# A change to a kernel

A Trainium2 kernel in Tile for eight cores. Each change is traced through the code before it is run; then its result is given, and at the end why.

## The inputs

From the reference program:

~~~python
kernel_name = 'mk_conv_seq_d2_conv_nchw256_r2_7018dc'
~~~

The reference program's inputs, by name, type and shape, before any split over the cores:

~~~text
x: bfloat16 [4, 128, 32, 32]
L0_conv_W_in1: bfloat16 [512, 128]
L0_conv_conv_w1: bfloat16 [256, 4]
L0_conv_conv_b1: bfloat16 [256]
L0_conv_W_x1: bfloat16 [40, 256]
L0_conv_W_dt1: bfloat16 [256, 8]
L0_conv_b_dt1: bfloat16 [256]
L0_conv_A_log1: bfloat16 [256, 16]
L0_conv_D_skip1: bfloat16 [256]
L0_conv_W_out1: bfloat16 [128, 256]
L0_conv_W_in2: bfloat16 [512, 128]
L0_conv_conv_w2: bfloat16 [256, 4]
L0_conv_conv_b2: bfloat16 [256]
L0_conv_W_x2: bfloat16 [40, 256]
L0_conv_W_dt2: bfloat16 [256, 8]
L0_conv_b_dt2: bfloat16 [256]
L0_conv_A_log2: bfloat16 [256, 16]
L0_conv_D_skip2: bfloat16 [256]
L0_conv_W_out2: bfloat16 [128, 256]
L1_conv_gamma0: bfloat16 [128]
L1_conv_beta0: bfloat16 [128]
L1_conv_w0: bfloat16 [128, 128, 3, 3]
L1_conv_gamma1: bfloat16 [128]
L1_conv_beta1: bfloat16 [128]
L1_conv_w1: bfloat16 [128, 128, 3, 3]
~~~

## The kernel

This version passes the check below.

~~~python
import numpy as np
import ml_dtypes
import concourse.bass as bass
import concourse.tile as tile
from concourse import mybir
from concourse.masks import make_identity
BF = mybir.dt.bfloat16
F32 = mybir.dt.float32
ACT = mybir.ActivationFunctionType
ALU = mybir.AluOpType
G8 = [list(range(8))]
CORES = ("core_a", "core_b", "hbm")
def input_shard_spec():
    return {"x": (None, CORES, None, None)}
def kernel(tc, ins, outs):
    nc = tc.nc
    out = outs[0]
    PSUM = bass.MemoryType.PSUM
    bfnp = ml_dtypes.bfloat16
    rows = np.arange(128)
    mx_np = np.zeros((128, 2, 16, 16), np.float32)
    for r in range(128):
        mx_np[r, (r // 16) % 2, r % 16, :] = 1.0
    mx_np = mx_np.astype(bfnp)
    cm_np = np.zeros((128, 8), np.float32)
    cm_np[rows, rows // 16] = 1.0
    cm_np = cm_np.astype(bfnp)
    gm_np = np.zeros((128, 2, 4, 4, 4), np.float32)
    for lb in range(4):
        gm_np[rows, 0, lb, rows // 32, lb] = 1.0 / 4096.0
        gm_np[rows, 1, lb, rows // 32, lb] = -1.0 / 4096.0
    gm_np = gm_np.reshape(128, 128)
    hm_np = np.zeros((8, 128, 2), np.float32)
    for r in range(8):
        hm_np[r, :, 0] = 0.0 if r % 2 == 0 else 1.0
        hm_np[r, :, 1] = 1.0 if r % 2 == 0 else 0.0
    mx_d = nc.inline_tensor(mx_np.reshape(128, 512), name="mx_c")
    cm_d = nc.inline_tensor(cm_np, name="cm_c")
    gm_d = nc.inline_tensor(gm_np, name="gm_c")
    hm_d = nc.inline_tensor(hm_np, name="hm_c")
    with (
        tc.tile_pool(name="cst", bufs=1) as cst,
        tc.tile_pool(name="wk", bufs=1) as wk,
        tc.tile_pool(name="dr", bufs=1, space=bass.MemoryType.DRAM) as dr,
    ):
        pid_act = nc.scalar.partition_id()
        pid_dve = nc.vector.partition_id()
        ident = cst.tile([128, 128], BF, name="ident")
        make_identity(nc, ident[:])
        xtok = wk.tile([128, 4, 128], BF, name="xtok")
        win = [cst.tile([128, 4, 128], BF, name=f"win{m}") for m in range(2)]
        cw = [cst.tile([128, 2, 4], BF, name=f"cw{m}") for m in range(2)]
        cb = [cst.tile([128, 2], BF, name=f"cb{m}") for m in range(2)]
        wx = [cst.tile([40, 256], BF, name=f"wx{m}") for m in range(2)]
        wdt = [cst.tile([128, 2, 8], BF, name=f"wdt{m}") for m in range(2)]
        bdt = [cst.tile([128, 256], BF, name=f"bdt{m}") for m in range(2)]
        alog = [cst.tile([128, 2, 16], BF, name=f"alog{m}") for m in range(2)]
        dsk = [cst.tile([128, 2], BF, name=f"dsk{m}") for m in range(2)]
        wout = [cst.tile([128, 256], BF, name=f"wout{m}") for m in range(2)]
        cwt = [cst.tile([128, 1152], BF, name=f"cwt{i}") for i in range(2)]
        mx = cst.tile([128, 2, 256], BF, name="mx")
        cmk = cst.tile([128, 8], BF, name="cmk")
        gm = cst.tile([128, 2, 4, 16], F32, name="gm")
        hm = cst.tile([128, 2], F32, name="hm")
        gb = cst.tile([128, 4], BF, name="gb")
        def W(n, m):
            return ins[f"L0_conv_{n}{m + 1}"]
        nc.sync.dma_start(out=xtok[:], in_=ins["x"][:, :, :, :].rearrange("b c (t r) w -> (c t) b (r w)", t=8))
        for m in range(2):
            nc.sync.dma_start(out=cw[m][:], in_=W("conv_w", m)[:, :].rearrange("(p k) j -> p k j", k=2))
            nc.sync.dma_start(out=win[m][:].rearrange("p (h k) c -> p h k c", h=2), in_=W("W_in", m)[:, :].rearrange("(h p k) c -> p h k c", h=2, k=2))
            nc.gpsimd.dma_start(out=alog[m][:], in_=W("A_log", m)[:, :].rearrange("(p k) n -> p k n", k=2))
        for m in range(2):
            nc.sync.dma_start(out=wx[m][:], in_=W("W_x", m)[:, :])
            nc.sync.dma_start(out=wdt[m][:], in_=W("W_dt", m)[:, :].rearrange("(p k) r -> p k r", k=2))
            nc.gpsimd.dma_start(out=cb[m][:], in_=W("conv_b", m)[:].rearrange("(p k) -> p k", k=2))
        for m in range(2):
            nc.gpsimd.memset(bdt[m][:], 0.0)
            nc.sync.dma_start(out=bdt[m][0:1, :], in_=W("b_dt", m)[:].unsqueeze(0))
        nc.sync.dma_start(out=mx[:], in_=mx_d[:, :].rearrange("p (a f) -> p a f", a=2))
        nc.sync.dma_start(out=cmk[:], in_=cm_d[:, :])
        for m in range(2):
            nc.sync.dma_start(out=dsk[m][:], in_=W("D_skip", m)[:].rearrange("(p k) -> p k", k=2))
        for m in range(2):
            nc.sync.dma_start(out=wout[m][:], in_=W("W_out", m)[:, :])
        par = cst.tile([128, 2, 2, 2], F32, name="par")
        aexp = cst.tile([128, 2, 32], F32, name="aexp")
        arep = cst.tile([128, 2, 2, 8, 16], BF, name="arep")
        abc = cst.tile([128, 2, 256], BF, name="abc")
        cwf = cst.tile([128, 2, 8], F32, name="cwf")
        gbf = cst.tile([128, 4], F32, name="gbf")
        onesE = cst.tile([128, 128], F32, name="onesE")
        one1 = cst.tile([128, 128], BF, name="one1")
        xT = wk.tile([128, 560], BF, name="xT")
        xS = wk.tile([128, 4, 128], BF, name="xS")
        xP = wk.tile([128, 4, 2, 8, 8], BF, name="xP")
        xcY = wk.tile([128, 2, 2, 4, 2, 8, 8], BF, name="xcY")
        perm = cst.tile([128, 2, 8, 8], BF, name="perm")
        wcT = cst.tile([128, 2, 2, 4, 128], BF, name="wcT")
        wzT = cst.tile([128, 2, 2, 128], BF, name="wzT")
        wxT = cst.tile([128, 2, 2, 40], BF, name="wxT")
        wxC = cst.tile([128, 2, 2, 8, 16], BF, name="wxC")
        wdtT = cst.tile([8, 2, 2, 128], BF, name="wdtT")
        wdd = cst.tile([128, 2, 2, 2, 128], BF, name="wdd")
        woT = cst.tile([128, 2, 2, 128], BF, name="woT")
        diagD = cst.tile([128, 2, 2, 128], BF, name="diagD")
        diagC = wk.tile([128, 2, 2, 4, 128], BF, name="diagC")
        sgn = cst.tile([128, 2, 1152], BF, name="sgn")
        esum = cst.tile([128, 2], F32, name="esum")
        ejk = cst.tile([128, 128], F32, name="ejk")
        cT = cst.tile([128, 2, 9, 128], BF, name="cT")
        eb = cst.tile([128, 2], F32, name="eb")
        enE = cst.tile([128, 1], F32, name="enE")
        gam1 = cst.tile([128, 1], F32, name="gam1")
        xc = wk.tile([128, 2, 2, 512], BF, name="xc")
        zs = wk.tile([128, 2, 4, 256], BF, name="zs")
        dt = wk.tile([128, 2, 4, 256], BF, name="dt")
        uT = wk.tile([128, 2, 4, 256], BF, name="uT")
        bcT = wk.tile([128, 2, 4, 32], BF, name="bcT")
        bc2 = wk.tile([128, 2, 4, 16], F32, name="bc2")
        cbs = wk.tile([128, 2, 4], F32, name="cbs")
        dcb = wk.tile([128, 2, 4, 128], BF, name="dcb")
        bm = wk.tile([128, 2, 2, 256], BF, name="bm")
        zz = wk.tile([128, 2048], BF, name="zz")
        BM8 = {}
        BD = [dr.tile([1, 128, 2048], BF, name=f"bd{m}") for m in range(2)]
        cm = wk.tile([128, 2, 8, 4, 2, 4, 8], BF, name="cm")
        xs = wk.tile([128, 4, 128], BF, name="xs")
        st = wk.tile([128, 4, 2], F32, name="st")
        sqj = wk.tile([128, 128], F32, name="sqj")
        big = wk.tile([128, 4736], BF, name="big")
        s128 = wk.tile([128, 3], F32, name="s128")
        sall = wk.tile([128, 9, 4], F32, name="sall")
        fall = [wk.tile([128, 8, 256], BF, name=f"fall{i}") for i in range(2)]
        xpad = wk.tile([128, 36, 34], BF, name="xpad")
        ypad = wk.tile([128, 18, 34], BF, name="ypad")
        hmx = cst.tile([128, 2, 2, 32], BF, name="hmx")
        sm = cst.tile([128, 12], F32, name="sm")
        ep0 = cst.tile([16, 3], F32, name="ep0")
        mhalf = cst.tile([128, 1], F32, name="mhalf")
        s16 = cst.tile([16, 3], F32, name="s16")
        bns = cst.tile([128, 2, 6], F32, name="bns")
        sv = cst.tile([128, 4], F32, name="sv")
        sg = cst.tile([128, 4], F32, name="sg")
        hx = cst.tile([128, 2, 2, 32], BF, name="hx")
        hy = cst.tile([128, 2, 32], BF, name="hy")
        res = wk.tile([128, 512], BF, name="res")
        fo = wk.tile([128, 2, 256], BF, name="fo")
        dm = wk.tile([128, 512], BF, name="dm")
        AE = [wk.tile([128, 4, 512], BF, name=f"ae{m}") for m in range(2)]
        man = tc.manual_schedule()
        man.__enter__()
        nc.vector.memset(dm[:], 0.0)
        nc.scalar.activation(ejk[:, 0:1], dm[:, 0:1], ACT.Exp)
        nc.gpsimd.memset(xT[:, 0:48], 0.0)
        nc.gpsimd.memset(one1[:], 0.0)
        nc.gpsimd.memset(one1[0:1, :], 1.0)
        nc.vector.memset(zz[:], 0.0)
        for m in range(2):
            nc.sync.dma_start(out=cm[:, m, :, :, :, :, :].rearrange("p a b c d e -> p (a b c d e)"), in_=zz[:])
            nc.sync.dma_start(out=BD[m][0, :, :], in_=zz[:])
        nc.sync.dma_start(out=gm[:].rearrange("p a b c -> p (a b c)"), in_=gm_d[:, :])
        for i, nm in enumerate(["gamma0", "beta0", "gamma1", "beta1"]):
            nc.sync.dma_start(out=gb[:, i : i + 1], in_=ins["L1_conv_" + nm][:].unsqueeze(1))
        scp = tc.alloc_tile_pool(name="scp", bufs=1)
        AT = {}
        DD = {}
        MODE = ["S", "P"]
        def aload(m, lb, t0=0, t1=8):
            a = scp.tile([128, 8, 512], BF, name=f"a{m}", tag=f"a{m}", bufs=3)
            AT[m, lb] = a
            nc.sync.dma_start(
                out=a[:, t0:t1, :].rearrange("p t f -> p (t f)"),
                in_=DD[m][lb, :, 2 * t0 : 2 * t1, :].rearrange("s a d -> s (a d)").unsqueeze(1).broadcast_to([8, 16, (t1 - t0) * 512]),
            )
        def amul(eng, m, lb, t0, t1):
            a = AT[m, lb][:, t0:t1, :].rearrange("p t (q d) -> p (t q) d", q=2)
            eng.tensor_tensor(a, a, abc[:, m, :].unsqueeze(1).broadcast_to([128, 2 * (t1 - t0), 256]), op=ALU.mult)
        def aexpo(m, lb, t0, t1):
            a = AT[m, lb][:, t0:t1, :]
            nc.scalar.activation(a, a, ACT.Exp)
        def bload(m, lb):
            b8 = scp.tile([128, 8, 256], BF, name=f"bm8{m}", tag=f"bm8{m}", bufs=2)
            BM8[m, lb] = b8
            nc.sync.dma_start(out=b8[:].rearrange("p t f -> p (t f)"), in_=BD[m][0, :, :])
        def bwrite(m, lb):
            bdv = BD[m][:]
            nc.sync.dma_start(
                out=bass.AP(tensor=bdv.tensor, offset=bdv.offset, ap=[[2048 + 16, 128], [1, 16]]),
                in_=bcT[:, m, lb, 0:16],
            )
        def bmask(eng, m, lb):
            eng.tensor_tensor(
                bm[:, m, :, :].rearrange("p a (s n) -> p a s n", n=16),
                bcT[:, m, lb, 0:16].unsqueeze(1).unsqueeze(1).broadcast_to([128, 2, 16, 16]),
                mx[:].rearrange("p a (s n) -> p a s n", n=16),
                op=ALU.mult,
            )
        with tc.tile_pool(name="pf", bufs=1, space=PSUM) as pf:
            def warm(n):
                wu = pf.tile([128, 512], F32, name="wu", tag="x", bufs=4)
                for _ in range(n):
                    nc.tensor.matmul(wu[:], dm[:, 0:128], dm[:], start=True, stop=True)
            def px(m, k):
                p = pf.tile([128, 512], F32, name="px", tag="x", bufs=4)
                for j in range(4):
                    nc.tensor.matmul(p[:], wcT[:, m, k, j, :], xT[:, j * 16 : j * 16 + 512], start=(j == 0), stop=(j == 3))
                nc.scalar.activation(xc[:, m, k, :], p[:], ACT.Silu, bias=par[:, m, 0, k : k + 1])
            def diagc(m):
                nc.vector.tensor_copy(cwf[:, m, :], cw[m][:].rearrange("p k j -> p (k j)"))
                for k in range(2):
                    for j in range(4):
                        if m == 0 and k == 1:
                            nc.scalar.activation(diagC[:, m, k, j, :], ident[:], ACT.Copy, scale=cwf[:, m, k * 4 + j : k * 4 + j + 1])
                        else:
                            nc.vector.tensor_scalar(diagC[:, m, k, j, :], ident[:], cwf[:, m, k * 4 + j : k * 4 + j + 1], None, op0=ALU.mult)
            def pw(m, k):
                p = pf.tile([128, 512], F32, name="pw", tag="w", bufs=2)
                nc.tensor.matmul(p[:], win[m][:, k, :], diagC[:, m, k, :, :].rearrange("p j c -> p (j c)"), start=True, stop=True)
                w = wcT[:, m, k, :, :].rearrange("p j c -> p (j c)")
                if m == 0:
                    nc.scalar.activation(w, p[:], ACT.Copy)
                else:
                    nc.vector.tensor_copy(w, p[:])
            def wdt_t(m):
                ptd = pf.tile([8, 2, 128], BF, name="ptd", tag="tr", bufs=2)
                for k in range(2):
                    nc.tensor.transpose(ptd[:, k, :], wdt[m][:, k, :], ident[:])
                nc.vector.tensor_copy(wdtT[:, m, :, :], ptd[:])
            def wx_t(m):
                ptx = pf.tile([128, 2, 40], BF, name="ptx", tag="tr", bufs=2)
                for k in range(2):
                    nc.tensor.transpose(ptx[:, k, :], wx[m][:, k:256:2], ident[0:40, 0:40])
                nc.vector.tensor_copy(wxT[:, m, :, :], ptx[:])
                nc.vector.tensor_copy(wxC[:, m, :, :, :], wxT[:, m, :, 24:40].unsqueeze(2).broadcast_to([128, 2, 8, 16]))
            def pdd(m):
                p = pf.tile([128, 512], F32, name="pdd", tag="w", bufs=2)
                for k in range(2):
                    nc.tensor.matmul(p[:, k * 256 : (k + 1) * 256], wx[m][0:8, k:256:2], wdtT[:, m, :, :].rearrange("r k d -> r (k d)"), start=True, stop=True)
                nc.vector.tensor_copy(wdd[:, m, :, :, :].rearrange("p a b d -> p (a b d)"), p[:])
            def a_rep(m):
                nc.gpsimd.tensor_scalar(
                    arep[:, m, :, :, :],
                    aexp[:, m, :].rearrange("p (k n) -> p k n", k=2).unsqueeze(2).broadcast_to([128, 2, 8, 16]),
                    -1.0,
                    None,
                    op0=ALU.mult,
                )
            def a_t(m):
                pta = pf.tile([128, 2, 128], BF, name="pta", tag="tr", bufs=2)
                for k in range(2):
                    nc.tensor.transpose(pta[:, k, :], arep[:, m, k, :, :].rearrange("p s n -> p (s n)"), ident[:])
                nc.vector.tensor_copy(abc[:, m, :], pta[:].rearrange("p k d -> p (k d)"))
            def wz_t(m):
                ptz = pf.tile([128, 2, 128], BF, name="ptz", tag="tr", bufs=2)
                for k in range(2):
                    nc.tensor.transpose(ptz[:, k, :], win[m][:, 2 + k, :], ident[:])
                nc.vector.tensor_copy(wzT[:, m, :, :], ptz[:])
            def pz(m, h):
                p = pf.tile([128, 2, 256], F32, name="pz", tag="x", bufs=4)
                for i in range(2):
                    lb = 2 * h + i
                    nc.tensor.matmul(p[:, i, :], xP[:, lb, :, :, :].rearrange("c q t s -> c (q t s)"), wzT[:, m, :, :].rearrange("p k d -> p (k d)"), start=(i == 0), stop=(i == 1), skip_group_check=True)
                nc.scalar.activation(zs[:, m, 2 * h : 2 * h + 2, :], p[:], ACT.Silu)
            def xproj(m):
                pb = pf.tile([128, 4, 32], F32, name="pb", tag="w", bufs=2)
                for lb in range(4):
                    for k in range(2):
                        nc.tensor.matmul(pb[:, lb, :], xc[:, m, k, lb * 128 : (lb + 1) * 128], wxT[:, m, k, 8:40], start=(k == 0), stop=(k == 1))
                nc.vector.tensor_copy(bcT[:, m, :, :], pb[:])
                bwrite(m, 1)
                bload(m, 1)
                bmask(nc.gpsimd, m, 0)
            def cmask(m):
                pr = pf.tile([128, 512], F32, name="pr", tag="w", bufs=2)
                for k in range(2):
                    nc.tensor.matmul(pr[:], wxC[:, m, k, :, :].rearrange("p s n -> p (s n)"), xc[:, m, k, :], start=(k == 0), stop=(k == 1))
                prv = pr[:].rearrange("p (l t q s) -> p l t q s", t=4, q=2, s=8)
                for tp in range(4):
                    nc.vector.tensor_tensor(
                        cm[:, m, :, tp, :, tp, :],
                        prv[:, :, tp, :, :],
                        cmk[:].unsqueeze(1).unsqueeze(1).broadcast_to([128, 8, 2, 8]),
                        op=ALU.mult,
                    )
            def xcy(m):
                for k in range(2):
                    for q in range(2):
                        nc.gpsimd.tensor_copy(
                            xcY[:, m, k, :, q, :, :],
                            xc[:, m, k, :].rearrange("c (a t q s) -> c a t q s", a=4, t=8, q=2)[:, :, :, q, :],
                        )
            def pdt(m, h):
                p = pf.tile([128, 2, 256], F32, name="pdt", tag="x", bufs=4)
                nc.tensor.matmul(
                    p[:].rearrange("p i (k d) -> p i k d", k=2),
                    one1[:],
                    bdt[m][:].rearrange("a (d k) -> a k d", k=2).unsqueeze(1).broadcast_to([128, 2, 2, 128]),
                    start=True,
                    stop=False,
                    skip_group_check=True,
                )
                for i in range(2):
                    lb = 2 * h + i
                    for kk in range(2):
                        nc.tensor.matmul(
                            p[:, i, :],
                            xc[:, m, kk, lb * 128 : (lb + 1) * 128],
                            wdd[:, m, kk, :, :].rearrange("p k d -> p (k d)"),
                            start=False,
                            stop=(i == 1 and kk == 1),
                            skip_group_check=True,
                        )
                nc.scalar.activation(dt[:, m, 2 * h : 2 * h + 2, :], p[:], ACT.Softplus)
                for i in range(2):
                    nc.sync.dma_start(
                        out=DD[m][2 * h + i, :, :, :].rearrange("s a d -> a s d"),
                        in_=dt[:, m, 2 * h + i, :],
                    )
            def umul(m, h, pf=pf, nb=2):
                ptc = pf.tile([128, 2, 2, 128], BF, name="ptc", tag="tr", bufs=nb)
                for i in range(2):
                    for k in range(2):
                        lb = 2 * h + i
                        nc.tensor.transpose(ptc[:, i, k, :], xc[:, m, k, lb * 128 : (lb + 1) * 128], ident[:])
                nc.vector.tensor_tensor(
                    uT[:, m, 2 * h : 2 * h + 2, :],
                    dt[:, m, 2 * h : 2 * h + 2, :],
                    ptc[:].rearrange("p a k d -> p a (k d)"),
                    op=ALU.mult,
                )
            def wo_t(m, pf, nb):
                pto = pf.tile([128, 2, 128], BF, name="pto", tag="tr", bufs=nb)
                for k in range(2):
                    nc.tensor.transpose(pto[:, k, :], wout[m][:, k:256:2], ident[:])
                nc.scalar.activation(woT[:, m, :, :], pto[:], ACT.Copy)
            def early(m, t, pool=pf, tag="x", nb=4):
                pfd = pool.tile([128, 2, 256], F32, name="pfd", tag=tag, bufs=nb)
                j = t // 2
                for q in range(2):
                    nc.tensor.matmul(
                        pfd[:, q, :],
                        mx[32 * j : 32 * j + 32, t % 2, q * 128 : (q + 1) * 128],
                        dt[32 * j : 32 * j + 32, m, 0, :],
                        start=(q == 0),
                        stop=(q == 1),
                        skip_group_check=True,
                    )
                nc.vector.tensor_tensor(
                    AE[m][:, t, :].rearrange("p (q d) -> p q d", q=2),
                    pfd[:],
                    abc[:, m, :].unsqueeze(1).broadcast_to([128, 2, 256]),
                    op=ALU.mult,
                )
            for m in range(2):
                DD[m] = dr.tile([4, 8, 16, 256], BF, name=f"dd{m}")
            warm(5)
            diagc(0)
            for m in range(2):
                nc.scalar.activation(aexp[:, m, :], alog[m][:].rearrange("p k n -> p (k n)"), ACT.Exp)
            pxt = pf.tile([128, 4, 128], BF, name="pxt", tag="tr", bufs=2)
            for b in range(4):
                nc.tensor.transpose(pxt[:, b, :], xtok[:, b, :], ident[:])
            nc.vector.tensor_copy(
                xT[:, 48:560].rearrange("c (l g b) -> c b g l", g=4, b=4),
                pxt[:].rearrange("c b (g l) -> c b g l", g=4),
            )
            for q in range(2):
                nc.gpsimd.tensor_copy(
                    xP[:, :, q, :, :],
                    xT[:, 48:560].rearrange("c (a t q s) -> c a t q s", a=4, t=8, q=2)[:, :, :, q, :],
                )
            nc.vector.tensor_copy(par[:, 0, 0, :], cb[0][:])
            nc.vector.tensor_copy(par[:, 1, 0, :], cb[1][:])
            a_rep(0)
            a_rep(1)
            pw(0, 0)
            pw(0, 1)
            nc.scalar.activation(ejk[:, 0:1], dm[:, 0:1], ACT.Silu)
            warm(1)
            diagc(1)
            pw(1, 0)
            px(0, 0)
            pw(1, 1)
            px(0, 1)
            px(1, 0)
            wz_t(0)
            px(1, 1)
            wz_t(1)
            wdt_t(0)
            wdt_t(1)
            pz(0, 0)
            pz(0, 1)
            wx_t(0)
            wx_t(1)
            pdd(0)
            pdd(1)
            pz(1, 0)
            pz(1, 1)
            xproj(0)
            xproj(1)
            for m in range(2):
                nc.gpsimd.tensor_copy(par[:, m, 1, :], dsk[m][:])
                for k in range(2):
                    nc.gpsimd.tensor_scalar(diagD[:, m, k, :], ident[:], par[:, m, 1, k : k + 1], None, op0=ALU.mult)
            xcy(0)
            xcy(1)
            nc.gpsimd.tensor_copy(perm[:].rearrange("p q t s -> p t q s"), ident[:].rearrange("p (t q s) -> p t q s", t=8, q=2))
            nc.gpsimd.tensor_copy(
                xS[:].rearrange("c a (s t) -> c a t s", t=8),
                xT[:, 48:560].rearrange("c (a t s) -> c a t s", a=4, t=8),
            )
            for m in range(2):
                if MODE[m] == "P":
                    nc.vector.tensor_tensor(bc2[:, m, :, :], bcT[:, m, :, 0:16], bcT[:, m, :, 16:32], op=ALU.mult)
                    nc.vector.tensor_reduce(cbs[:, m, :], bc2[:, m, :, :], axis=mybir.AxisListType.X, op=ALU.add)
            pdt(0, 0)
            aload(0, 0, 4, 8)
            cmask(0)
            pdt(1, 0)
            aload(1, 0, 4, 8)
            cmask(1)
            a_t(0)
            a_t(1)
            pdt(0, 1)
            umul(0, 0)
            umul(1, 0)
            pdt(1, 1)
            nc.scalar.activation(ejk[:, 0:1], dm[:, 0:1], ACT.Exp)
            early(0, 1)
            early(1, 1)
            aload(0, 1)
            aload(1, 1)
        with tc.tile_pool(name="ps", bufs=1, space=PSUM) as ps, tc.tile_pool(name="sc", bufs=1) as sc:
            H = {}
            Y = {}
            BT = {}
            def bmat(m, l, h, last):
                lb, t = l // 8, l % 8
                j = t // 2
                for q in range(2):
                    nc.tensor.matmul(
                        h[:, q * 256 : (q + 1) * 256],
                        BM8[m, lb][:, t, q * 128 : (q + 1) * 128] if lb else bm[32 * j : 32 * j + 32, m, t % 2, q * 128 : (q + 1) * 128],
                        uT[:, m, lb, :] if lb else uT[32 * j : 32 * j + 32, m, lb, :],
                        start=(q == 0),
                        stop=(last and q == 1),
                        skip_group_check=True,
                    )
            def bstep(m, l):
                if l > 31 or (MODE[m] == "P" and l > 30):
                    return
                h = ps.tile([128, 512], F32, name=f"h{m}", tag=f"h{m}", bufs=2)
                if MODE[m] == "P":
                    H[m, l] = h[:]
                    bmat(m, l, h, l == 0)
                else:
                    bmat(m, l, h, True)
                    bt = sc.tile([128, 512], BF, name=f"b{m}", tag=f"b{m}", bufs=8)
                    H[m, l] = bt[:]
                    nc.scalar.activation(bt[:], h[:], ACT.Copy)
            def av(m, l):
                lb, t = l // 8, l % 8
                return AE[m][:, t, :] if l < 4 else AT[m, lb][:, t, :]
            def mstep(m, l):
                a = av(m, l)
                nc.vector.tensor_tensor(a, a, H[m, l - 1], op=ALU.mult)
                if l < 31 and MODE[m] == "P":
                    nc.tensor.matmul(H[m, l], ident[:], a, start=False, stop=True, skip_group_check=True)
            def hstep(m, l):
                if MODE[m] == "S":
                    nc.vector.tensor_tensor(H[m, l], av(m, l), H[m, l], op=ALU.add)
            def ystep(m, l):
                lb, t = l // 8, l % 8
                if MODE[m] == "P":
                    if l == 0:
                        return
                    a = av(m, l)
                else:
                    a = H[m, l]
                for q in range(2):
                    g = 2 * q + t // 4
                    nc.tensor.matmul(
                        Y[lb][32 * g : 32 * g + 32, m, :],
                        cm[:, m, l // 4, t % 4, q, :, :].rearrange("p a s -> p (a s)"),
                        a[:, q * 256 : (q + 1) * 256],
                        start=False,
                        stop=(t == 7 and q == 1),
                        skip_group_check=True,
                        tile_position=(0, 32 * g),
                    )
            def yinit(lb):
                y = ps.tile([128, 2, 256], F32, name="y", tag="y", bufs=2)
                Y[lb] = y
                for m in range(2):
                    for k in range(2):
                        nc.tensor.matmul(y[:, m, k * 128 : (k + 1) * 128], xcY[:, m, k, lb, :, :, :].rearrange("d q t s -> d (q t s)"), diagD[:, m, k, :], start=(m == 0 and k == 0), stop=False, skip_group_check=True)
                    if MODE[m] == "P":
                        nc.tensor.matmul(y[:, m, :], dcb[:, m, lb, :], uT[:, m, lb, :], start=False, stop=False, skip_group_check=True)
            YGS = {}
            def op_gate(lb):
                yg = sc.tile([128, 4, 128], BF, name="yg", tag="yg", bufs=2)
                YGS[lb] = yg
                nc.vector.tensor_tensor(yg[:].rearrange("p (m k) d -> p m (k d)", m=2), Y[lb][:], zs[:, :, lb, :], op=ALU.mult)
            def op_trans(lb):
                pyt = ps.tile([128, 4, 128], BF, name="pyt", tag="tr", bufs=1)
                for i in range(4):
                    nc.tensor.transpose(pyt[:, i, :], YGS[lb][:, i, :], ident[:])
                ygT = sc.tile([128, 4, 128], BF, name="ygT", tag="ygT", bufs=2)
                nc.scalar.activation(
                    ygT[:].rearrange("p i (q s t) -> p (i q) t s", q=2, t=8),
                    pyt[:].rearrange("p i (q t s) -> p (i q) t s", q=2, t=8),
                    ACT.Copy,
                )
                YGS[lb] = ygT
            def op_out(lb):
                po = ps.tile([128, 128], F32, name="po", tag="o", bufs=1)
                nc.tensor.matmul(po[:], xS[:, lb, :], ident[:], start=True, stop=False)
                for i in range(4):
                    nc.tensor.matmul(po[:], YGS[lb][:, i, :], woT[:, i // 2, i % 2, :], start=False, stop=(i == 3))
                nc.scalar.activation(xs[:, lb, :], po[:], ACT.Copy, accum_out=st[:, lb, 0:1])
                incs.append(
                    cc.remote_dma_broadcast_einops(
                        big[lb::4, 64:4160].rearrange("p (b t f) -> p b t f", b=4, t=8),
                        xs[:, lb, :],
                        remote_sem=cc.sems[0],
                        repeat="R (g b t) f -> S (R g) b t f",
                        sizes={"b": 4, "t": 8},
                    )
                )
                nc.scalar.activation(sqj[:], po[:], ACT.Square, accum_out=st[:, lb, 1:2])
            def unit(U):
                r = U % 8
                return r % 2, 1 + U // 8, (r // 2) * 2, (r // 2) * 2 + 2
            def cv_sgn(eng, i, h):
                if h == 0:
                    eng.tensor_scalar(sgn[:, i, :], cwt[i][:], 3.0e38, 1.0, op0=ALU.mult, op1=ALU.min)
                else:
                    eng.tensor_scalar(sgn[:, i, :], sgn[:, i, :], -1.0, None, op0=ALU.max)
            def cv_trans(i, g):
                sv_ = sgn[:, i, :].rearrange("o (i a) -> o a i", a=9)
                pcw = ps.tile([128, 3, 128], BF, name="pcw", tag=f"h{(3 * i + g) % 2}", bufs=2)
                for j in range(3):
                    nc.tensor.transpose(pcw[:, j, :], sv_[:, g * 3 + j, :], ident[:])
                if g == 1:
                    nc.vector.tensor_copy(cT[:, i, g * 3 : g * 3 + 3, :], pcw[:])
                else:
                    nc.scalar.activation(cT[:, i, g * 3 : g * 3 + 3, :], pcw[:], ACT.Copy)
            PEE = {}
            def cv_mean_pe(i):
                sv_ = sgn[:, i, :].rearrange("o (i a) -> o a i", a=9)
                wv_ = cwt[i][:].rearrange("o (i a) -> o a i", a=9)
                pee = ps.tile([128, 128], F32, name="pee", tag=("o", "tr")[i], bufs=1)
                PEE[i] = pee
                for j in range(9):
                    nc.tensor.matmul(pee[:], sv_[:, j, :], wv_[:, j, :], start=(j == 0), stop=(j == 8))
            def cv_mean(i):
                nc.vector.scalar_tensor_tensor(ejk[:], PEE[i][:], 1.0, ident[:], op0=ALU.mult, op1=ALU.mult, accum_out=esum[:, i : i + 1])
            def cv_fin_pe():
                PEE[2] = ps.tile([128, 2], F32, name="pe", tag="o", bufs=1)
                nc.tensor.matmul(PEE[2][:], onesE[:], esum[:], start=True, stop=True)
            def cv_fin():
                nc.vector.tensor_copy(eb[:], PEE[2][:])
                nc.vector.tensor_scalar(enE[:], eb[:, 0:1], eb[:, 0:1], 1.0e-30, op0=ALU.mult, op1=ALU.max)
                nc.vector.reciprocal(enE[:], enE[:])
                nc.vector.tensor_scalar(sall[:, 8, 2:3], enE[:], 8.0e-5, None, op0=ALU.mult)
            dve_x = {l: [] for l in range(40)}
            pe_x = {l: [] for l in range(40)}
            act_x = {l: [] for l in range(40)}
            pool_x = {l: [] for l in range(40)}
            sp_x = {l: [] for l in range(40)}
            for m in range(2):
                dve_x[1 + m].append(lambda m=m: amul(nc.vector, m, 0, 4, 6))
                act_x[2 + m].append(lambda m=m: aexpo(m, 0, 4, 6))
                pool_x[0].append(lambda m=m: amul(nc.gpsimd, m, 0, 6, 8))
                act_x[3 + m].append(lambda m=m: aexpo(m, 0, 6, 8))
            for U in range(24):
                u = unit(U)
                if U % 8 in (2, 5, 7):
                    dve_x[U + 3].append(lambda u=u: amul(nc.vector, *u))
                else:
                    pool_x[max(U - 1, 0)].append(lambda u=u: amul(nc.gpsimd, *u))
                act_x[U + 5].append(lambda u=u: aexpo(*u))
            for lb in range(3):
                l0 = 8 * lb + 8
                dve_x[l0].append(lambda lb=lb: op_gate(lb))
                pe_x[l0 + 1].append(lambda lb=lb: op_trans(lb))
                pe_x[l0 + 3].append(lambda lb=lb: op_out(lb))
                pe_x[l0 - 2].append(lambda lb=lb: yinit(lb + 1))
            for m in range(2):
                sp_x[2].append(lambda m=m: aload(m, 2))
                sp_x[9].append(lambda m=m: aload(m, 3))
                sp_x[1].append(lambda m=m: bwrite(m, 2))
                sp_x[1].append(lambda m=m: bload(m, 2))
                sp_x[16].append(lambda m=m: bwrite(m, 3))
                sp_x[16].append(lambda m=m: bload(m, 3))
                sp_x[5].append(lambda m=m: nc.sync.dma_start(out=cwt[m][:], in_=ins[f"L1_conv_w{m}"][:, :, :, :].rearrange("o i a b -> o (i a b)")))
            for h in range(2):
                pool_x[26 + h].append(lambda h=h: cv_sgn(nc.gpsimd, 0, h))
            pool_x[24].append(lambda: [nc.gpsimd.memset(xpad[:], 0.0), nc.gpsimd.memset(ypad[:], 0.0)])
            def small_prep():
                nc.gpsimd.tensor_copy(gbf[:], gb[:])
                nc.gpsimd.memset(ep0[:], 0.0)
                nc.gpsimd.memset(ep0[:, 1:2], 1e-5)
                nc.gpsimd.memset(mhalf[:], -0.5)
                nc.gpsimd.memset(sall[:, 8, :], 0.0)
                nc.gpsimd.tensor_scalar(gam1[:], gbf[:, 2:3], 8.0**0.5, None, op0=ALU.mult)
                nc.gpsimd.tensor_copy(hmx[:].rearrange("p a b w -> p a (b w)"), hm[:].unsqueeze(2).broadcast_to([128, 2, 64]))
            def hm_load():
                pid_pool = nc.gpsimd.partition_id()
                nc.gpsimd.dma_start(out=hm[:], in_=hm_d[bass.ds(pid_pool, 1), :, :].rearrange("a p f -> (a p) f"))
            pool_x[23].append(hm_load)
            pool_x[25].append(small_prep)
            def dcbs(lb):
                for m in range(2):
                    if MODE[m] == "P":
                        nc.vector.tensor_scalar(dcb[:, m, lb, :], perm[:].rearrange("p q t s -> p (q t s)"), cbs[:, m, lb : lb + 1], None, op0=ALU.mult)
            for m in range(2):
                pe_x[4 + m].append(lambda m=m: umul(m, 1, ps, 1))
                pe_x[6 + m].append(lambda m=m: wo_t(m, ps, 1))
            for lb in range(4):
                dve_x[max(1, 8 * lb - 4)].insert(0, lambda lb=lb: dcbs(lb))
            pe_x[2].insert(0, lambda: yinit(0))
            pe_x[2].append(lambda: [ystep(m, l) for l in range(3) for m in range(2)])
            for m in range(2):
                dve_x[1].insert(m, lambda m=m: early(m, 3, ps, "y", 2))
                act_x[2].insert(m, lambda m=m: nc.scalar.activation(AE[m][:, 3, :], AE[m][:, 3, :], ACT.Exp))
            def run(q, l):
                for f in q[l]:
                    f()
            big_ready = [nc.gpsimd.memset(big[:, 0:64], 0.0), nc.gpsimd.memset(big[:, 4160:4736], 0.0)]
            nc.gpsimd.memset(onesE[:], 1.0 / 147456.0)
            incs = []
            with tc.collective(replica_groups=G8, shared_outs=[big[:], s128[:], sall[:], fall[0][:], fall[1][:]], sems=5) as cc:
                bstep(0, 0)
                for m in range(2):
                    nc.scalar.activation(AE[m][:, 1, :], AE[m][:, 1, :], ACT.Exp)
                bstep(1, 0)
                bstep(0, 1)
                bstep(1, 1)
                for m in range(2):
                    early(m, 2, ps, "y", 2)
                    nc.scalar.activation(AE[m][:, 2, :], AE[m][:, 2, :], ACT.Exp)
                bstep(0, 2)
                bstep(0, 3)
                run(pool_x, 0)
                for l in range(1, 32):
                    mstep(0, l)
                    mstep(1, l)
                    run(act_x, l)
                    hstep(0, l)
                    run(dve_x, l)
                    bstep(1, l + 1)
                    bstep(0, l + 3)
                    if l > 2:
                        for m in range(2):
                            ystep(m, l)
                    run(pe_x, l)
                    run(pool_x, l)
                    run(sp_x, l)
                yg = sc.tile([128, 4, 128], BF, name="yg", tag="yg", bufs=2)
                ygT = sc.tile([128, 4, 128], BF, name="ygT", tag="ygT", bufs=2)
                for m in (1, 0):
                    nc.vector.tensor_tensor(yg[:, 2 * m : 2 * m + 2, :].rearrange("p k d -> p (k d)"), Y[3][:, m, :], zs[:, m, 3, :], op=ALU.mult)
                for m in (1, 0):
                    pyt = ps.tile([128, 2, 128], BF, name="pyt", tag="tr" if m else "o", bufs=1)
                    for k in range(2):
                        nc.tensor.transpose(pyt[:, k, :], yg[:, 2 * m + k, :], ident[:])
                    o_ = ygT[:, 2 * m : 2 * m + 2, :].rearrange("p i (q s t) -> p (i q) t s", q=2, t=8)
                    i_ = pyt[:].rearrange("p i (q t s) -> p (i q) t s", q=2, t=8)
                    if m:
                        nc.scalar.activation(o_, i_, ACT.Copy)
                    else:
                        nc.vector.tensor_copy(o_, i_)
                YGS[3] = ygT
                op_out(3)
                pst = ps.tile([16, 3], F32, name="pst", tag="y", bufs=2)
                for lb in range(3):
                    nc.tensor.matmul(pst[:, 0:2], gm[:, 0, lb, :], st[:, lb, :], start=(lb == 0), stop=False, skip_group_check=True)
                    nc.tensor.matmul(pst[:, 2:3], gm[:, 1, lb, :], st[:, lb, 0:1], start=False, stop=False, skip_group_check=True)
                cv_trans(0, 0)
                cv_trans(0, 1)
                nc.tensor.matmul(pst[:, 0:2], gm[:, 0, 3, :], st[:, 3, :], start=False, stop=False, skip_group_check=True)
                nc.tensor.matmul(pst[:, 2:3], gm[:, 1, 3, :], st[:, 3, 0:1], start=False, stop=True, skip_group_check=True)
                nc.vector.tensor_tensor(s16[:], pst[:], ep0[:], op=ALU.add)
                inc1 = cc.remote_dma_broadcast_einops(s128[:], s16[:], remote_sem=cc.sems[1], repeat="R p f -> S (R p) f")
                cc.wait_inc(cc.sems[0], sum(incs), acquire=[big[:]])
                cc.wait_inc(cc.sems[1], inc1, acquire=[s128[:]])
                for h in range(2):
                    cv_sgn(nc.vector, 1, h)
                cv_trans(0, 2)
                cv_mean_pe(0)
                for g in range(3):
                    cv_trans(1, g)
                cv_mean_pe(1)
                def warm2(n):
                    wu = ps.tile([128, 512], F32, name="wu", tag="y", bufs=2)
                    for _ in range(n):
                        nc.tensor.matmul(wu[:], dm[:, 0:128], dm[:], start=True, stop=True)
                warm2(4)
                nc.vector.tensor_copy(res[:], big[:, bass.ds(pid_dve * 512 + 64, 512)])
                nc.vector.scalar_tensor_tensor(sm[:, 0:1], s128[:, 2:3], s128[:, 0:1], s128[:, 1:2], op0=ALU.mult, op1=ALU.add)
                nc.gpsimd.tensor_tensor(sm[:, 1:2], sm[:, 0:1], mhalf[:], op=ALU.pow)
                nc.vector.tensor_tensor(sm[:, 2:3], s128[:, 2:3], gbf[:, 0:1], op=ALU.mult)
                nc.vector.tensor_tensor(sm[:, 3:4], sm[:, 1:2], gbf[:, 0:1], op=ALU.mult)
                nc.vector.scalar_tensor_tensor(sm[:, 4:5], sm[:, 2:3], sm[:, 1:2], gbf[:, 1:2], op0=ALU.mult, op1=ALU.add)
                sc0, bi0 = sm[:, 3:4], sm[:, 4:5]
                for r0, r1 in ((2, 13), (13, 18)):
                    nc.scalar.activation(
                        xpad[:, r0:r1, 1:33],
                        big[:, bass.ds(pid_act * 512 + 32 * r0, 32 * (r1 - r0))].rearrange("p (r w) -> p r w", w=32),
                        ACT.Relu,
                        bias=bi0,
                        scale=sc0,
                    )
                halo = big[:, bass.ds(pid_dve * 512, 1152)].rearrange("p (g r w) -> p g r w", g=2, w=32)[:, :, 0:2, :]
                nc.vector.tensor_scalar(hx[:], halo, sc0, bi0, op0=ALU.mult, op1=ALU.add)
                for g in range(2):
                    nc.vector.scalar_tensor_tensor(xpad[:, 18 * g : 18 * g + 2, 1:33], hx[:, g, :, :], 0.0, hmx[:, g, :, :], op0=ALU.max, op1=ALU.mult)
                cv_mean(0)
                cv_mean(1)
                pc1 = []
                for i, (r0, r1) in enumerate(((0, 10), (10, 16))):
                    p = ps.tile([128, r1 - r0, 32], F32, name="pc1", tag="h0", bufs=2)
                    pc1.append(p)
                    for j in range(9):
                        dy, dx = j // 3, j % 3
                        nc.tensor.matmul(p[:], cT[:, 0, j, :], xpad[:, r0 + 1 + dy : r1 + 1 + dy, dx : dx + 32], start=(j == 0), stop=(j == 8))
                    nc.vector.bn_stats(bns[:, i, :], p[:].rearrange("p r w -> p (r w)"))
                cv_fin_pe()
                pch = ps.tile([128, 2, 32], F32, name="pch", tag="h1", bufs=2)
                for j in range(9):
                    dy, dx = j // 3, j % 3
                    nc.tensor.matmul(pch[:], cT[:, 0, j, :], xpad[:, dy : dy + 18 : 17, dx : dx + 32], start=(j == 0), stop=(j == 8))
                nc.vector.bn_aggr(sv[:, 0:2], bns[:])
                nc.vector.scalar_tensor_tensor(sv[:, 2:3], sv[:, 0:1], sv[:, 0:1], sv[:, 1:2], op0=ALU.mult, op1=ALU.add)
                nc.vector.tensor_scalar(sv[:, 3:4], sv[:, 0:1], -0.125, None, op0=ALU.mult)
                inc2 = cc.remote_dma_broadcast_einops(sall[:, 0:8, :], sv[:], remote_sem=cc.sems[2], repeat="R p f -> S p R f")
                cc.wait_inc(cc.sems[2], inc2, acquire=[sall[:]])
                cv_fin()
                warm2(12)
                nc.vector.tensor_reduce(sg[:], sall[:].rearrange("p r f -> p f r"), axis=mybir.AxisListType.X, op=ALU.add)
                nc.vector.scalar_tensor_tensor(sm[:, 6:7], sg[:, 0:1], sg[:, 3:4], sg[:, 2:3], op0=ALU.mult, op1=ALU.add)
                nc.gpsimd.tensor_tensor(sm[:, 7:8], sm[:, 6:7], mhalf[:], op=ALU.pow)
                nc.vector.tensor_tensor(sm[:, 8:9], sg[:, 3:4], gam1[:], op=ALU.mult)
                nc.vector.tensor_tensor(sm[:, 9:10], sm[:, 7:8], gam1[:], op=ALU.mult)
                nc.vector.scalar_tensor_tensor(sm[:, 10:11], sm[:, 8:9], sm[:, 7:8], gbf[:, 3:4], op0=ALU.mult, op1=ALU.add)
                sc1, bi1 = sm[:, 9:10], sm[:, 10:11]
                for i, (r0, r1) in enumerate(((1, 11), (11, 17))):
                    nc.scalar.activation(ypad[:, r0:r1, 1:33], pc1[i][:], ACT.Relu, bias=bi1, scale=sc1)
                nc.vector.tensor_scalar(hy[:], pch[:], sc1, bi1, op0=ALU.mult, op1=ALU.add)
                nc.vector.scalar_tensor_tensor(ypad[:, 0:18:17, 1:33], hy[:], 0.0, hmx[:, :, 0, :], op0=ALU.max, op1=ALU.mult)
                for h in range(2):
                    pc2 = ps.tile([128, 8, 32], F32, name="pc2", tag="h1", bufs=2)
                    for j in range(9):
                        dy, dx = j // 3, j % 3
                        nc.tensor.matmul(pc2[:], cT[:, 1, j, :], ypad[:, 8 * h + dy : 8 * h + dy + 8, dx : dx + 32], start=(j == 0), stop=(j == 8))
                    nc.vector.scalar_tensor_tensor(fo[:, h, :], pc2[:].rearrange("p r w -> p (r w)"), eb[:, 1:2], res[:, 256 * h : 256 * h + 256], op0=ALU.mult, op1=ALU.add)
                    inc3 = cc.remote_dma_broadcast_einops(fall[h][:], fo[:, h, :], remote_sem=cc.sems[3 + h], repeat="R p f -> S p R f")
                ov = out[:, :, :, :].rearrange("b c (a h r) w -> h a c b (r w)", a=2, h=2)
                for h in range(2):
                    cc.wait_inc(cc.sems[3 + h], inc3, acquire=[fall[h][:]])
                    for a in range(2):
                        (nc.scalar if a else nc.sync).dma_start(out=ov[h, a], in_=fall[h][:, a::2, :])
        man.__exit__(None, None, None)
        scp.release()
~~~

## The check

Each version is built for the chip and then run in the instruction-level simulator with its race detector on. The run must end, and the outputs must be finite and agree with the reference within bounds. A version can fail by a data race, a semaphore race, a deadlock, NaN or inf, wrong values, a read of memory that it has not written, or a refusal by the build. The simulator fills memory that was never written with NaN and refuses most reads of bytes that still belong to an earlier tile. Tile gives a tile its slot at its first write; tiles of one tag take their slots in the order in which the code first writes them, while other ready work may be reordered; a deadlock over slots is found when the kernel is built. The race detector takes semaphore waits and drains, with what follows from them, as order. Queue order serves between TensorE's matmuls and transposes, except in the row-tile case below; on another engine it does not order a compute instruction's write after an earlier compute instruction's read, whatever the distance. It also counts as data races, when nothing orders them, two engines on one PSUM bank and 32-partition quadrant, reads included; two matmuls from different row tiles of one tiling mode into one bank and quadrant; and two Pool instructions in which different Q7 cores both read or both write the same 16 partitions, the cores being counted from each operand's start partition. A wait on an engine's compute instruction covers its earlier compute instructions. Most reads of SBUF or PSUM bytes last written under another tensor's name are refused, padding included.

## Change 1, to the kernel above

~~~diff
--- before.py
+++ after.py
@@ -151,6 +151,8 @@
         man = tc.manual_schedule()
         man.__enter__()
         nc.vector.memset(dm[:], 0.0)
+        nc.vector.tensor_copy(ejk[:, 2:3], dm[:, bass.ds(pid_dve, 1)])
+        nc.scalar.activation(ejk[:, 1:2], dm[:, bass.ds(pid_act, 1)], ACT.Copy)
         nc.scalar.activation(ejk[:, 0:1], dm[:, 0:1], ACT.Exp)
         nc.gpsimd.memset(xT[:, 0:48], 0.0)
         nc.gpsimd.memset(one1[:], 0.0)
@@ -539,7 +541,7 @@
                     eng.tensor_scalar(sgn[:, i, :], sgn[:, i, :], -1.0, None, op0=ALU.max)
             def cv_trans(i, g):
                 sv_ = sgn[:, i, :].rearrange("o (i a) -> o a i", a=9)
-                pcw = ps.tile([128, 3, 128], BF, name="pcw", tag=f"h{(3 * i + g) % 2}", bufs=2)
+                pcw = ps.tile([128, 3, 128], BF, name="pcw", tag=f"h{g % 2}" if i == 0 else ("h1", "tr", "h1")[g], bufs=1 if i and g == 1 else 2)
                 for j in range(3):
                     nc.tensor.transpose(pcw[:, j, :], sv_[:, g * 3 + j, :], ident[:])
                 if g == 1:
@@ -690,15 +692,12 @@
                     cv_sgn(nc.vector, 1, h)
                 cv_trans(0, 2)
                 cv_mean_pe(0)
-                for g in range(3):
-                    cv_trans(1, g)
                 cv_mean_pe(1)
                 def warm2(n):
                     wu = ps.tile([128, 512], F32, name="wu", tag="y", bufs=2)
                     for _ in range(n):
                         nc.tensor.matmul(wu[:], dm[:, 0:128], dm[:], start=True, stop=True)
                 warm2(4)
-                nc.vector.tensor_copy(res[:], big[:, bass.ds(pid_dve * 512 + 64, 512)])
                 nc.vector.scalar_tensor_tensor(sm[:, 0:1], s128[:, 2:3], s128[:, 0:1], s128[:, 1:2], op0=ALU.mult, op1=ALU.add)
                 nc.gpsimd.tensor_tensor(sm[:, 1:2], sm[:, 0:1], mhalf[:], op=ALU.pow)
                 nc.vector.tensor_tensor(sm[:, 2:3], s128[:, 2:3], gbf[:, 0:1], op=ALU.mult)
@@ -717,6 +716,7 @@
                 nc.vector.tensor_scalar(hx[:], halo, sc0, bi0, op0=ALU.mult, op1=ALU.add)
                 for g in range(2):
                     nc.vector.scalar_tensor_tensor(xpad[:, 18 * g : 18 * g + 2, 1:33], hx[:, g, :, :], 0.0, hmx[:, g, :, :], op0=ALU.max, op1=ALU.mult)
+                nc.vector.tensor_copy(res[:], big[:, bass.ds(pid_dve * 512 + 64, 512)])
                 cv_mean(0)
                 cv_mean(1)
                 pc1 = []
@@ -738,7 +738,9 @@
                 inc2 = cc.remote_dma_broadcast_einops(sall[:, 0:8, :], sv[:], remote_sem=cc.sems[2], repeat="R p f -> S p R f")
                 cc.wait_inc(cc.sems[2], inc2, acquire=[sall[:]])
                 cv_fin()
-                warm2(12)
+                for g in range(3):
+                    cv_trans(1, g)
+                warm2(8)
                 nc.vector.tensor_reduce(sg[:], sall[:].rearrange("p r f -> p f r"), axis=mybir.AxisListType.X, op=ALU.add)
                 nc.vector.scalar_tensor_tensor(sm[:, 6:7], sg[:, 0:1], sg[:, 3:4], sg[:, 2:3], op0=ALU.mult, op1=ALU.add)
                 nc.gpsimd.tensor_tensor(sm[:, 7:8], sm[:, 6:7], mhalf[:], op=ALU.pow)
~~~

### Trace

1. Hunks in order.
 - Hunk 1 adds a VectorE copy dm[:, pid_dve] -> ejk[:, 2:3] and a ScalarE Copy dm[:, pid_act] -> ejk[:, 1:2].
 - Hunk 2 changes the `pcw` tags: (0,0) h0, (0,1) h1, (0,2) h0, (1,0) h1, (1,1) tr with bufs=1, (1,2) h1.
 - Hunk 3 removes the three `cv_trans(1, g)` and the `res` copy from their early places.
 - Hunk 4 puts the `res` copy after the xpad halo writes.
 - Hunk 5 puts `cv_trans(1, g)` after `cv_fin()` and cuts warm2 from 12 to 8.

2. Hunk 1: are the bytes written? `nc.vector.memset(dm[:], 0.0)` stands directly above and covers all 512 columns. The ids run 0..7 over eight cores, so columns 0..7 lie inside. dm and ejk are SBUF tiles; a bf16 element may start at any 2-byte address, and the fp32 outputs are at bytes 8 and 4. Both operands are legal. The same-engine read after write on VectorE is unsafe without a wait, as the Trainium skill's VectorE page says, but no `tile_critical` encloses it and Tile records the dependency. The ScalarE read waits on VectorE in the same way.

3. Does ejk get into trouble later? Columns 1 and 2 are disjoint from column 0, which ScalarE writes with Exp and Silu. The next whole write is `cv_mean`, `ejk[:]` by VectorE, a tracked write after write. Nobody reads columns 1 or 2. ScalarE Copy is a filler function of every table set, so the Exp after it is undisturbed.

4. Hunk 2, PSUM space: h0 2, h1 2, y 2, tr 1, o 1 make 8 banks. pcw is 3*128*2 = 768 bytes, within one bank. The expression `bufs=1 if i and g == 1 else 2` gives 2 for (0,1) and 1 only for (1,1), agreeing with the tr tag's bufs=1 elsewhere. No bank is added.

5. h0 by hand: the last loop tiles of m=0 are done, then pcw(0,0), pcw(0,2), pc1[0], pc1[1]. Each pcw is freed by its ScalarE copy into cT, which has no dependence on pc1. Both pc1 tiles stay live until the ypad activations. Would a late pcw want h0? Formerly (1,1) did; now it takes tr, so no later tile asks for h0 at all.

6. tr by hand: pyt for m=1, then `PEE[1]` with tag "tr", then pcw(1,1). PEE[1] is last read by `cv_mean(1)`, issued on VectorE well before pc1's statistics. pcw(1,1) therefore gets the slot without waiting on anything behind it. The o tag's `PEE[2]` is read by `cv_fin()` and is separate.

7. h1 by hand: the loop's h1 tiles and pcw(0,1) are released; pch takes slot A and lives until `nc.vector.tensor_scalar(hy[:], pch[:], ...)`, which is after the transposes. pcw(1,0) takes slot B. What does pcw(1,2) take? Slots come from the free ones, so B, after ScalarE's copy of pcw(1,0), which needs only its own transposes.

8. Suppose instead pcw(1,2) had to await A. hy needs sc1 and bi1, from sall, sg and the Pool `pow`. On VectorE it also stands behind the pcw(1,1) copy, whose transposes precede (1,2) on TensorE. ScalarE would stall at the (1,2) copy, yet hy needs no ScalarE result; the ypad activations come after. No cycle closes even then. The two pc2 tiles later find pcw(1,2) and pch released.

9. Is cT[:, 1] ready? All three groups, 0..2, 3..5, 6..8, are written before `pc2` reads `cT[:, 1, j, :]` with j 0..8. ScalarE writes groups 0 and 2, VectorE group 1, each disjoint. Their source `sgn[:, 1, :]` is still produced by `cv_sgn(nc.vector, 1, h)` ahead of `cv_mean_pe(1)`. cT[:, 0] readers touch other bytes.

10. Bank conflicts at the new place: pc1 (h0) and pch (h1 A) are idle there; warm2(8) writes y; VectorE reads tr while TensorE writes h1 B. Separate banks throughout, and two live tiles never share one.

11. `res`: the copy still follows `cc.wait_inc(cc.sems[0], sum(incs), acquire=[big[:]])`. Remote writes to big are complete, and no later write to big appears. Its range ends at 7*512+64+512 = 4160, inside 4736. fo reads res long after. No wait or increment was removed with the moved lines; inc2 and its wait stay put, and the transposes do not touch sall.

12. Weighing: semaphores and shapes are unchanged, and the values computed are the same. The riskiest new access is the pcw(1,2) write in h1 while pch is live; the copy of pcw(1,0) into cT frees its slot, and step 8 finds no cycle under the other assignment. The forecast is a pass, with slight doubt left for the builder's slot handling.

Verdict before the run: it passes the check (chance of passing: 90 in 100).

### Result

The version passed the check.

## Why change 1 passed

A near version deadlocked:

~~~text
concourse.bass_interp.DeadlockException: Deadlock detected!
Tile pcw_1382 (needed by I-1383, InstMatmult from kernel.py::546) is waiting for a slot of tag 'h0' of pool 'ps' (bufs=2); all of that tag's slots are held by pc1_1334, pc1_1345.
If the tiles on a line above must be live at the same time, raise bufs= for their tag or give some of them another tag.
Core 0, ins I-1384, InstMatmult from kernel.py::546 deadlocked waiting for instruction I-1383, InstMatmult from kernel.py::546 to start in instruction I-1384
Core 0, ins I-1385, InstMatmult from kernel.py::546 deadlocked waiting for instruction I-1383, InstMatmult from kernel.py::546 to start in instruction I-1385
[cut]
~~~

From that version to this one:

~~~diff
--- before.py
+++ after.py
@@ -542,5 +542,5 @@
             def cv_trans(i, g):
                 sv_ = sgn[:, i, :].rearrange("o (i a) -> o a i", a=9)
-                pcw = ps.tile([128, 3, 128], BF, name="pcw", tag=f"h{(3 * i + g) % 2}", bufs=2)
+                pcw = ps.tile([128, 3, 128], BF, name="pcw", tag=f"h{g % 2}" if i == 0 else ("h1", "tr", "h1")[g], bufs=1 if i and g == 1 else 2)
                 for j in range(3):
                     nc.tensor.transpose(pcw[:, j, :], sv_[:, g * 3 + j, :], ident[:])
~~~

The weak place is the move of `cv_trans(1, g)` to after `cv_fin()`. There both `pc1` tiles fill tag h0 (`bufs=2`) and stay live until the two `ypad` activations, which need `sc1` and `bi1`.

The near version kept `tag=f"h{(3 * i + g) % 2}"`, so group (1,1) gave (3+1) % 2 = 0 and asked for h0. Its message says this: `pcw_1382` waits for tag 'h0', whose slots are held by `pc1_1334` and `pc1_1345`. The cycle closes because that tile's VectorE copy (`if g == 1`) stands before the `sg` reduction that leads to `sc1`, so `pc1` could not be released. The message names the slots and the holders; the VectorE leg is read from the code.

Here `("h1", "tr", "h1")[g]` sends (1,1) to tr, whose last holder `PEE[1]` is freed by `cv_mean(1)` before `pc1`. Groups (1,0) and (1,2) use the h1 slot that `pch` leaves free. In the kernel before the change the old formula was safe, since group (1,1) was written and copied before `pc1` existed.

The rule is the stated one that a tile waits for a slot of its tag. It comes from the check and the message, not a skill page.

On a chip. No chip run of this version is shown, and a pass in the simulator leaves that open.

The trace in hindsight. Steps 5 and 6 decided it: no tile after `pc1` asks for h0, and group (1,1) takes tr after `cv_mean(1)` has read `PEE[1]`. Step 5 did not spell out the cycle that the old formula would now close through VectorE and `sc1`; the near run shows the deadlock on h0, and that leg is read from the code. Recounts agree: 768 bytes for `pcw`, 8 banks, and 7*512+64+512 = 4160 for `res`. Step 7 leaned on "Slots come from the free ones", and step 8 covered the other assignment without a cycle. The pass settles the doubt about slot handling at the build; step 8's alternative was not run.

To carry over. When a block that allocates PSUM tiles moves later in a manual schedule, recheck which tiles hold each tag's slots at the new place, and whether their release depends on an instruction queued behind the moved block's own copies.
